# A change to a kernel

A Trainium2 kernel in Tile for eight cores. Each change is traced through the code before it is run; then its result is given, and at the end why.

## The inputs

From the reference program:

~~~python
kernel_name = 'mk_flamingo_gated_d1_seqx_r4_f0c29f'
~~~

The reference program's inputs, by name, type and shape, before any split over the cores:

~~~text
x: bfloat16 [64, 128, 512]
ctx_2048: bfloat16 [64, 128, 512]
g_xattn: bfloat16 [1]
g_ffn: bfloat16 [1]
L0_xattn_Wh: bfloat16 [4, 128, 128]
L0_xattn_wg_w: bfloat16 [512, 512]
L0_xattn_wo_w: bfloat16 [512, 512]
L0_xattn_gn_gamma: bfloat16 [512]
L0_xattn_gn_beta: bfloat16 [512]
L0_ffn_gate_w: bfloat16 [1408, 512]
L0_ffn_up_w: bfloat16 [1408, 512]
L0_ffn_down_w: bfloat16 [512, 1408]
L0_ffn_gate_s: bfloat16 [1408]
L0_ffn_up_s: bfloat16 [1408]
L0_ffn_down_s: bfloat16 [512]
~~~

## The kernel

This version passes the check below.

~~~python
import contextlib
import numpy as np
import ml_dtypes
from concourse import mybir
BF = mybir.dt.bfloat16
F32 = mybir.dt.float32
ALU = mybir.AluOpType
ACT = mybir.ActivationFunctionType
G8 = [list(range(8))]
NB = 8
H = 4
NJ = 11
FS = 704
def input_shard_spec():
    r = ("core_a", "core_b", "hbm")
    return {
        "x": (r, None, None),
        "ctx_2048": (r, None, None),
        "L0_ffn_gate_w": (r, None),
        "L0_ffn_up_w": (r, None),
        "L0_ffn_down_w": (r, None),
        "L0_ffn_gate_s": (r,),
        "L0_ffn_up_s": (r,),
        "L0_ffn_down_s": (r,),
    }
def _decay_T():
    gam = 1.0 - 2.0 ** (-5.0 - np.arange(H, dtype=np.float64))
    idx = np.arange(128, dtype=np.float64)
    expo = idx[None, :] - idx[:, None]
    d = np.where(expo[None] <= 0, gam[:, None, None] ** np.minimum(expo[None], 0.0), 0.0)
    dn = d / np.sqrt(d.sum(axis=-1))[:, None, :]
    dn = dn / np.sqrt(128.0)
    return np.ascontiguousarray(dn.transpose(2, 0, 1).reshape(128, H * 128)).astype(np.float32)
LAT = 0.3
class Buf:
    def __init__(self, pool, make):
        self.pool, self.make, self.t = pool, make, None
        self.users = 0
    def __call__(self):
        if self.t is None:
            self.t = self.make()
        return self.t
class Plan:
    def __init__(self):
        self.ops, self.writers, self.free = [], {}, {}
    def pool(self, name, n):
        self.free[name] = n
    def add(self, eng, dur, fn, r=(), w=(), prio=0.0, bufs=(), lag=0.0):
        deps = set()
        for t in r:
            deps.update(self.writers.get(t, ()))
        i = len(self.ops)
        for t in w:
            self.writers.setdefault(t, []).append(i)
        for b in bufs:
            b.users += 1
        self.ops.append((eng, dur, fn, sorted(deps), prio, list(bufs), lag))
        return i
    def emit(self):
        n = len(self.ops)
        finish, owned, left = {}, set(), {}
        for op in self.ops:
            for b in op[5]:
                left[b] = b.users
        waiting = set(range(n))
        busy, running, order, t = {}, [], [], 0.0
        releases = []
        while waiting or running:
            for e in [e for e in running if e[0] <= t + 1e-9]:
                running.remove(e)
                for b in self.ops[e[1]][5]:
                    left[b] -= 1
                    if left[b] == 0:
                        releases.append((t + LAT, b.pool))
            for x in [x for x in releases if x[0] <= t + 1e-9]:
                releases.remove(x)
                self.free[x[1]] += 1
            nxt = [e[0] for e in running] + [x[0] for x in releases]
            ready = []
            for i in waiting:
                eng, dur, fn, deps, prio, bufs, lag = self.ops[i]
                at, ok = 0.0, True
                for d in deps:
                    if d not in finish:
                        ok = False
                        break
                    f = finish[d] + (0.02 if self.ops[d][0] == eng else LAT)
                    at = max(at, f)
                if not ok:
                    continue
                if at > t + 1e-9:
                    nxt.append(at)
                    continue
                ready.append((prio, i))
            ready.sort()
            for prio, i in ready:
                eng, dur, fn, deps, _, bufs, lag = self.ops[i]
                if busy.get(eng, 0.0) > t + 1e-9:
                    nxt.append(busy[eng])
                    continue
                need = {}
                for b in bufs:
                    if b not in owned:
                        need[b.pool] = need.get(b.pool, 0) + 1
                if any(self.free[p] < c for p, c in need.items()):
                    continue
                for b in bufs:
                    if b not in owned:
                        owned.add(b)
                        self.free[b.pool] -= 1
                busy[eng] = t + dur
                finish[i] = t + dur + lag
                running.append((t + dur + lag, i))
                nxt += [t + dur, t + dur + lag]
                waiting.discard(i)
                order.append(i)
            nxt = [x for x in nxt if x > t + 1e-9]
            if not nxt:
                assert not waiting, "no progress"
                break
            t = min(nxt)
        self.times = (finish, order)
        for i in order:
            self.ops[i][2]()
def kernel(tc, ins, outs):
    nc = tc.nc
    out = outs[0]
    pe, dve, act, pool_e = nc.tensor, nc.vector, nc.scalar, nc.gpsimd
    ET = mybir.EngineType
    pl = Plan()
    add = pl.add
    ident_d = nc.inline_tensor(np.eye(128, dtype=np.float32).astype(ml_dtypes.bfloat16), name="ident_c")
    decay_d = nc.inline_tensor(_decay_T(), name="decay_c")
    with tc.sbuf_pool(name="sb", bufs=1) as P, tc.sbuf_pool(name="wk", bufs=2) as WK, \
            tc.psum_pool(name="psa", bufs=4) as PS, tc.psum_pool(name="psf", bufs=4) as PSF, \
            contextlib.ExitStack() as stack:
        pl.pool("ps", 4)
        pl.pool("pf", 4)
        def ps_buf(dt=F32):
            return Buf("ps", lambda: PS.tile([128, 512 if dt == F32 else 1024], dt, name="ps", tag="ps"))
        def pf_buf(dt=F32):
            return Buf("pf", lambda: PSF.tile([128, 512 if dt == F32 else 1024], dt, name="pf", tag="pf"))
        def wk_buf(shape, dt, tag, bufs):
            pl.free.setdefault(tag, bufs)
            return Buf(tag, lambda: WK.tile(shape, dt, name=tag, tag=tag, bufs=bufs))
        ident = P.tile([128, 128], BF, name="ident")
        X = P.tile([128, NB, 512], BF, name="X")
        C = P.tile([128, NB, 512], BF, name="C", tag="cv")
        wh = P.tile([128, H, 128], BF, name="wh")
        x_in, c_in = ins["x"], ins["ctx_2048"]
        nload = [0]
        def load(dst, src, kb, tok):
            nload[0] += 1
            add("SP", 0.06 + kb / 330.0, lambda: nc.sync.dma_start(out=dst, in_=src), w=[tok], prio=nload[0], lag=2.0)
        load(X[:, 0, :], x_in[0], 131, ("X", 0))
        load(C[:, 0, :], c_in[0], 131, ("C", 0))
        load(ident[:], ident_d[:, :], 33, "ident")
        load(wh[:], ins["L0_xattn_Wh"].rearrange("h d e -> d h e"), 131, "wh")
        for b in range(1, NB):
            load(X[:, b, :], x_in[b], 131, ("X", b))
            load(C[:, b, :], c_in[b], 131, ("C", b))
        decay = P.tile([128, H * 128], F32, name="decay")
        wg = P.tile([128, 4, 512], BF, name="wg")
        wo = P.tile([128, 4, 512], BF, name="wo")
        gw, uw, dw = ins["L0_ffn_gate_w"], ins["L0_ffn_up_w"], ins["L0_ffn_down_w"]
        gn = P.tile([128, 2, 512], BF, name="gn")
        un = P.tile([128, 2, 512], BF, name="un")
        dn = P.tile([64, 1408], BF, name="dn")
        gsc = P.tile([128, 2], BF, name="gsc")
        usc = P.tile([128, 2], BF, name="usc")
        dsc = P.tile([64, 1], BF, name="dsc")
        load(decay[:], decay_d[:, :], 262, "decay")
        for w, (src, t, s, ts) in enumerate(((gw, gn, ins["L0_ffn_gate_s"], gsc), (uw, un, ins["L0_ffn_up_s"], usc))):
            load(t[:, 0, :], src[0:128, :], 131, ("wn", w))
            load(t[:48, 1, :], src[128:176, :], 50, ("wn", w))
            load(ts[:, 0:1], s[0:128].unsqueeze(1), 5, ("wn", w))
            load(ts[:48, 1:2], s[128:176].unsqueeze(1), 5, ("wn", w))
            if w == 0:
                load(wg[:], ins["L0_xattn_wg_w"].rearrange("(k p) e -> p k e", p=128), 524, "wg")
        load(dn[:], dw[:, :], 180, ("wn", 2))
        load(dsc[:], ins["L0_ffn_down_s"][0:64].unsqueeze(1), 5, ("wn", 2))
        gb = P.tile([8, 128], BF, name="gb")
        load(gb[0:4, :], ins["L0_xattn_gn_gamma"].rearrange("(k p) -> k p", p=128), 5, "gb")
        load(gb[4:8, :], ins["L0_xattn_gn_beta"].rearrange("(k p) -> k p", p=128), 5, "gb")
        tg0 = P.tile([128, 2], BF, name="tg0")
        load(tg0[:, 0:1], ins["g_xattn"][:].partition_broadcast(128), 5, "tg0")
        load(tg0[:, 1:2], ins["g_ffn"][:].partition_broadcast(128), 5, "tg0")
        load(wo[:], ins["L0_xattn_wo_w"].rearrange("(k p) e -> p k e", p=128), 524, "wo")
        nhalf = P.tile([128, 8], F32, name="nhalf")
        warm = P.tile([128, 1], F32, name="warm")
        tg = P.tile([128, 2], F32, name="tg")
        add("POOL", 0.1, lambda: pool_e.memset(nhalf[:], -0.5), w=["nhalf"], prio=-100)
        add("ACT", 1.5, lambda: act.activation(warm[:], nhalf[:, 0:1], ACT.Silu), r=["nhalf"], prio=-100)
        recv = P.tile([128, 8, 64], BF, name="recv")
        AT = P.tile([128, H * 128], BF, name="AT")
        walls = [P.tile([128, 8, FS], BF, name="wall%d" % w) for w in range(3)]
        part = P.tile([128, H * 128], BF, name="part")
        stack.enter_context(tc.manual_schedule(engines={ET.PE, ET.DVE, ET.Activation, ET.Pool, ET.SP}))
        ccs = contextlib.ExitStack()
        cc0 = ccs.enter_context(tc.collective(
            replica_groups=G8, shared_outs=[recv[:], AT[:]] + [w[:] for w in walls], sems=5))
        def copy(eng, dst, src):
            return act.copy(dst, src) if eng == "ACT" else dve.tensor_copy(dst, src)
        whT = P.tile([128, H, 128], BF, name="whT")
        G = P.tile([128, H, 128], BF, name="G")
        tpw, gps = ps_buf(BF), ps_buf()
        def f():
            for h in range(H):
                pe.transpose(tpw()[:, h * 128:(h + 1) * 128], wh[:, h, :], ident[:])
        add("PE", 0.5, f, r=["wh", "ident"], w=["tpw"], prio=-50, bufs=[tpw])
        add("ACT", 0.5, lambda: act.copy(whT[:].rearrange("p h d -> p (h d)"), tpw()[:, 0:512]), r=["tpw"], w=["whT"], prio=-50, bufs=[tpw])
        def f():
            for h in range(H):
                pe.matmul(gps()[:, h * 128:(h + 1) * 128], whT[:, h, :], whT[:, h, :], start=True, stop=True)
        add("PE", 0.5, f, r=["whT"], w=["gps"], prio=-50, bufs=[gps])
        add("ACT", 0.5, lambda: act.copy(G[:].rearrange("p h d -> p (h d)"), gps()[:]), r=["gps"], w=["G"], prio=-50, bufs=[gps])
        def ln_ops(key, src, toks, eps, prio, bufs=()):
            mv = P.tile([128, 2], F32, name="mv_%s_%d" % key)
            rr = P.tile([128, 1], F32, name="rr_%s_%d" % key)
            def f():
                st = WK.tile([128, 6], F32, name="st", tag="st", bufs=2)
                vv = WK.tile([128, 1], F32, name="vv", tag="vv", bufs=3)
                dve.bn_stats(st[:], src())
                dve.bn_aggr(mv[:], st[:])
                dve.tensor_scalar(vv[:], mv[:, 1:2], eps, None, op0=ALU.add)
                hold[key] = vv
            add("DVE", 0.85, f, r=toks, w=[("mv",) + key], prio=prio, bufs=bufs)
            add("POOL", 0.6, lambda: pool_e.tensor_tensor(rr[:], hold[key][:], nhalf[:, 0:1], ALU.pow),
                r=[("mv",) + key, "nhalf"], w=[("rr",) + key], prio=prio)
            return mv, rr
        hold = {}
        xnT = P.tile([128, 4, NB, 128], BF, name="xnT")
        kT = P.tile([128, 4, NB, 128], BF, name="kT")
        kgT = P.tile([128, NB, H, 128], BF, name="kgT", tag="xg")
        sc = pf_buf()
        V = None
        sb_V = {}
        def get_V():
            if "V" not in sb_V:
                sb_V["V"] = P.tile([128, NB, 512], BF, name="V", tag="cv")
            return sb_V["V"]
        WT = P.tile([128, 4, NB * 128], BF, name="WT")
        for b in range(NB):
            def cchain(b=b):
                tpc, pkg = ps_buf(BF), ps_buf()
                def f():
                    for k in range(4):
                        pe.transpose(tpc()[:, k * 128:(k + 1) * 128], C[:, b, k * 128:(k + 1) * 128], ident[:])
                add("PE", 0.25, f, r=[("C", b), "ident"], w=[("tpc", b), "Cdone"], prio=b, bufs=[tpc])
                add("ACT", 0.48, lambda: act.copy(kT[:, :, b, :], tpc()[:, 0:512].rearrange("p (k s) -> p k s", k=4)),
                    r=[("tpc", b)], w=[("kT", b)], prio=b, bufs=[tpc])
                def f():
                    for h in range(H):
                        pe.matmul(pkg()[:, h * 128:(h + 1) * 128], G[:, h, :], kT[:, h, b, :], start=True, stop=True)
                add("PE", 0.25, f, r=[("kT", b), "G"], w=[("pkg", b)], prio=b, bufs=[pkg])
                add("ACT", 0.5, lambda: act.copy(kgT[:, b].rearrange("p h s -> p (h s)"), pkg()[:]),
                    r=[("pkg", b)], w=[("kgT", b)], prio=b, bufs=[pkg])
            def xchain(b=b):
                mv, rr = ln_ops(("l1", b), lambda: X[:, b, :], [("X", b)], 1e-5, b)
                xn, tpx = wk_buf([128, 512], BF, "xn", 2), ps_buf(BF)
                add("DVE", 0.33, lambda: dve.tensor_scalar(xn()[:], X[:, b, :], mv[:, 0:1], rr[:], op0=ALU.subtract, op1=ALU.mult),
                    r=[("rr", "l1", b)], w=[("xn", b)], prio=b - 0.5, bufs=[xn])
                def f():
                    for k in range(4):
                        pe.transpose(tpx()[:, k * 128:(k + 1) * 128], xn()[:, k * 128:(k + 1) * 128], ident[:])
                add("PE", 0.25, f, r=[("xn", b), "ident"], w=[("tpx", b)], prio=b - 0.5, bufs=[xn, tpx])
                add("DVE", 0.32, lambda: dve.tensor_copy(xnT[:, :, b, :], tpx()[:, 0:512].rearrange("p (k s) -> p k s", k=4)),
                    r=[("tpx", b)], w=[("xnT", b)], prio=b - 0.5, bufs=[tpx])
                def f():
                    for h in range(H):
                        pe.matmul(sc()[:, h * 128:(h + 1) * 128], kgT[:, b, h, :], xnT[:, h, b, :],
                                  start=(b == 0 and h == 0), stop=(b == NB - 1), skip_group_check=True)
                add("PE", 0.25, f, r=[("kgT", b), ("xnT", b), "sc"], w=["sc"], prio=b - 0.5, bufs=[sc])
            xchain()
            cchain()
        add("DVE", 0.65, lambda: dve.tensor_tensor(part[:], sc()[:], decay[:], ALU.mult), r=["sc", "decay"], w=["part", "kgdone"], prio=-20, bufs=[sc])
        def bcast(dst, src, sem, **kw):
            n = cc0.remote_dma_broadcast_einops(dst, src, remote_sem=cc0.sems[sem], **kw)
            cc0.wait_inc(cc0.sems[sem], n, acquire=[dst])
        add("POOL", 0.3, lambda: bcast(recv[:], part[:], 0, rearrange="R p (S c) -> S p R c", sizes={"c": 64}),
            r=["part"], w=["recv"], prio=-20, lag=1.1)
        pa = ps_buf()
        Ab = P.tile([128, 64], BF, name="Ab")
        Am = P.tile([128, 64], BF, name="Am")
        def f():
            for r in range(8):
                pe.matmul(pa()[:, 0:64], ident[:], recv[:, r, :], start=(r == 0), stop=(r == 7))
        add("PE", 0.3, f, r=["recv"], w=["pa"], prio=-20, bufs=[pa])
        add("ACT", 0.25, lambda: act.activation(Ab[:], pa()[:, 0:64], ACT.Abs), r=["pa"], w=["Ab"], prio=-20, bufs=[pa])
        add("DVE", 0.1, lambda: dve.tensor_scalar(Am[:], Ab[:], 1.0, None, op0=ALU.max), r=["Ab"], w=["Am"], prio=-20)
        add("POOL", 0.3, lambda: bcast(AT[:].rearrange("p (r c) -> p r c", r=8), Am[:], 1, repeat="R p c -> S p R c"),
            r=["Am"], w=["AT", "ATs"], prio=-20, lag=1.1)
        wst = [P.tile([128, FS], BF, name="wst%d" % w) for w in range(3)]
        dps = P.tile([64, 1408], BF, name="dps")
        net = ["ATs"]
        def share(w, prio):
            def f():
                bcast(walls[w][:], wst[w][:], 2 + w, repeat="R p f -> S p R f")
            prev = "ATs" if w == 0 else ("trig", w - 1)
            add("POOL", 0.3, f, r=[("wst", w), prev], w=[("trig", w)], prio=-19 + 0.1 * w)
            add("NET", 4.4, lambda: None, r=[("trig", w)], w=[("wall", w)], prio=w)
        for w, t, ts in ((0, gn, gsc), (1, un, usc)):
            def prep(w=w, t=t, ts=ts):
                sct, tp = wk_buf([128, 2, 512], BF, "wsc", 2), ps_buf(BF)
                def f():
                    dve.tensor_scalar(sct()[:, 0, :], t[:, 0, :], ts[:, 0:1], None, op0=ALU.mult)
                    dve.tensor_scalar(sct()[:48, 1, :], t[:48, 1, :], ts[:48, 1:2], None, op0=ALU.mult)
                add("DVE", 0.65, f, r=[("wn", w)], w=[("wsc", w)], prio=8.2 + w, bufs=[sct])
                def f():
                    tv = tp()[:, 0:FS].rearrange("p (k c) -> p k c", k=4)
                    for k in range(4):
                        pe.transpose(tv[:, k, 0:128], sct()[:, 0, k * 128:(k + 1) * 128], ident[:])
                        pe.transpose(tv[:, k, 128:176], sct()[:48, 1, k * 128:(k + 1) * 128], ident[:48, :48])
                add("PE", 0.5, f, r=[("wsc", w)], w=[("wtp", w)], prio=8.2 + w, bufs=[sct, tp])
                add("ACT", 0.7, lambda: act.copy(wst[w][:], tp()[:, 0:FS]), r=[("wtp", w)], w=[("wst", w)], prio=8.2 + w, bufs=[tp])
            prep()
            share(w, 0)
        def f():
            dnv = dn[:].rearrange("p (r c) -> p r c", r=8)
            dve.tensor_scalar(dps[:, 0:1024].rearrange("p (r c) -> p r c", r=8), dnv[:, :, 0:128], dsc[:, 0:1], None, op0=ALU.mult)
            dve.tensor_scalar(dps[:, 1024:1408].rearrange("p (r c) -> p r c", r=8), dnv[:, :, 128:176], dsc[:, 0:1], None, op0=ALU.mult)
        add("DVE", 1.0, f, r=[("wn", 2)], w=[("wsc", 2)], prio=10.2)
        tpd = ps_buf(BF)
        def f():
            for j in range(NJ):
                pe.transpose(tpd()[:, j * 64:(j + 1) * 64], dps[:, j * 128:(j + 1) * 128], ident[:64, :64])
        add("PE", 0.6, f, r=[("wsc", 2)], w=[("wtp", 2)], prio=10.2, bufs=[tpd])
        add("ACT", 0.7, lambda: act.copy(wst[2][:], tpd()[:, 0:FS]), r=[("wtp", 2)], w=[("wst", 2)], prio=10.2, bufs=[tpd])
        share(2, 0)
        tpg = ps_buf(BF)
        gbT = P.tile([128, 8], F32, name="gbT")
        add("PE", 0.1, lambda: pe.transpose(tpg()[:, 0:8], gb[:], ident[:8, :8]), r=["gb", "ident"], w=["tpg"], prio=11, bufs=[tpg])
        add("DVE", 0.1, lambda: dve.tensor_copy(gbT[:], tpg()[:, 0:8]), r=["tpg"], w=["gbT"], prio=11, bufs=[tpg])
        add("ACT", 0.25, lambda: act.activation(tg[:], tg0[:], ACT.Tanh), r=["tg0"], w=["tg"], prio=11)
        for b in range(NB):
            def vchain(b=b):
                pv = pf_buf()
                e = "ACT" if b % 2 else "DVE"
                def f():
                    for h in range(H):
                        pe.matmul(pv()[:, h * 128:(h + 1) * 128], kT[:, h, b, :], wh[:, h, :], start=True, stop=True)
                add("PE", 0.25, f, r=[("kT", b), "Cdone"], w=[("pv", b)], prio=8.1 + 0.5 * b, bufs=[pv])
                add(e, 0.6, lambda: copy(e, get_V()[:, b, :], pv()[:]), r=[("pv", b)], w=[("V", b)], prio=8.1 + 0.5 * b, bufs=[pv])
            vchain()
        for q in range(2):
            for e in range(4):
                def wchain(q=q, e=e):
                    pw = pf_buf()
                    def f():
                        for k in range(4):
                            pe.matmul(pw()[:], wg[:, k, e * 128:(e + 1) * 128], xnT[:, k, 4 * q:4 * q + 4, :], start=(k == 0), stop=(k == 3))
                    add("PE", 1.0, f, r=["wg"] + [("xnT", 4 * q + i) for i in range(4)], w=[("pw", q, e)], prio=10 + 4 * q, bufs=[pw])
                    add("ACT", 0.5, lambda: act.activation(WT[:, e, q * 512:(q + 1) * 512], pw()[:], ACT.Relu),
                        r=[("pw", q, e)], w=[("WT", q)], prio=10 + 4 * q, bufs=[pw])
                wchain()
        lf = P.tile([128, 2, 4, 8, 48], BF, name="lf")
        for w in range(2):
            def lchain(w=w):
                def f():
                    dve.tensor_copy(lf[:, w], walls[w][:].rearrange("p r (k c) -> p k r c", k=4)[:, :, :, 128:176])
                add("DVE", 0.9, f, r=[("wall", w)], w=[("lf", w)], prio=18)
            lchain()
        def w_block(w, k, j):
            if j < 8:
                return walls[w][:, j, k * 176:k * 176 + 128]
            q = 128 * (j - 8)
            return lf[:, w, k, :, :].rearrange("p r c -> p (r c)")[:, q:q + 128]
        x1 = P.tile([128, NB, 512], F32, name="x1")
        sb_x = {}
        def get_xn2T():
            if 0 not in sb_x:
                sb_x[0] = P.tile([128, 4, NB, 128], BF, name="xn2T", tag="xg")
            return sb_x[0]
        def attn_tail(b):
            pr = 20 + 10 * b - 15
            if b == 0:
                pr = -10
            po, tp, pw, tp2 = ps_buf(), ps_buf(BF), ps_buf(), ps_buf(BF)
            yn, yT, wy = [wk_buf([128, 512], BF, nm, 2) for nm in ("yn", "yT", "wy")]
            xn = wk_buf([128, 512], BF, "xn", 2)
            nm = P.tile([128, 1], F32, name="nm%d" % b)
            def f():
                for h in range(H):
                    pe.matmul(po()[:, h * 128:(h + 1) * 128], AT[:, h * 128:(h + 1) * 128], get_V()[:, b, h * 128:(h + 1) * 128], start=True, stop=True)
            add("PE", 0.27, f, r=["AT", ("V", b), ("wo_done", b - 2)], w=[("po", b)], prio=pr, bufs=[po])
            mv, rr = ln_ops(("o", b), lambda: po()[:], [("po", b)], 1e-3, pr, bufs=[po])
            add("DVE", 0.08, lambda: dve.scalar_tensor_tensor(nm[:], mv[:, 0:1], -1.0, rr[:], op0=ALU.mult, op1=ALU.mult),
                r=[("rr", "o", b)], w=[("nm", b)], prio=pr)
            add("ACT", 0.66, lambda: act.activation(yn()[:], po()[:], ACT.Identity, bias=nm[:], scale=rr[:]),
                r=[("nm", b)], w=[("yn", b)], prio=pr, bufs=[po, yn])
            def f():
                for k in range(4):
                    pe.transpose(tp()[:, k * 128:(k + 1) * 128], yn()[:, k * 128:(k + 1) * 128], ident[:])
            add("PE", 0.27, f, r=[("yn", b)], w=[("ytp", b)], prio=pr, bufs=[yn, tp])
            def f():
                for k in range(4):
                    act.activation(yT()[:, k * 128:(k + 1) * 128], tp()[:, k * 128:(k + 1) * 128], ACT.Identity,
                                   bias=gbT[:, 4 + k:5 + k], scale=gbT[:, k:k + 1])
            add("ACT", 1.1, f, r=[("ytp", b), "gbT"], w=[("yT", b)], prio=pr, bufs=[tp, yT])
            add("DVE", 0.33, lambda: dve.tensor_tensor(wy()[:].rearrange("p (k s) -> p k s", k=4), yT()[:].rearrange("p (k s) -> p k s", k=4),
                                                     WT[:, :, b * 128:(b + 1) * 128], ALU.mult),
                r=[("yT", b), ("WT", b // 4)], w=[("wy", b)], prio=pr, bufs=[yT, wy])
            def f():
                for k in range(4):
                    pe.matmul(pw()[:], wy()[:, k * 128:(k + 1) * 128], wo[:, k, :], start=(k == 0), stop=(k == 3))
            add("PE", 1.06, f, r=[("wy", b), "wo"], w=[("pwo", b), ("wo_done", b)], prio=pr, bufs=[wy, pw])
            add("DVE", 0.67, lambda: dve.scalar_tensor_tensor(x1[:, b, :], pw()[:], tg[:, 0:1], X[:, b, :], op0=ALU.mult, op1=ALU.add),
                r=[("pwo", b), "tg"], w=[("x1", b)], prio=pr, bufs=[pw])
            mv2, rr2 = ln_ops(("l2", b), lambda: x1[:, b, :], [("x1", b)], 1e-5, pr)
            add("DVE", 0.33, lambda: dve.tensor_scalar(xn()[:], x1[:, b, :], mv2[:, 0:1], rr2[:], op0=ALU.subtract, op1=ALU.mult),
                r=[("rr", "l2", b)], w=[("xn2", b)], prio=pr, bufs=[xn])
            def f():
                for k in range(4):
                    pe.transpose(tp2()[:, k * 128:(k + 1) * 128], xn()[:, k * 128:(k + 1) * 128], ident[:])
            add("PE", 0.27, f, r=[("xn2", b)], w=[("xtp", b)], prio=pr, bufs=[xn, tp2])
            add("DVE", 0.32, lambda: dve.tensor_copy(get_xn2T()[:, :, b, :], tp2()[:, 0:512].rearrange("p (k s) -> p k s", k=4)),
                r=[("xtp", b), "kgdone"], w=[("xn2T", b)], prio=pr, bufs=[tp2])
        def ffn(b):
            pr = 20 + 10 * b
            hd = wk_buf([128, 12, 128], BF, "hd", 3)
            for g in range(6):
                def group(g=g):
                    js = [2 * g, 2 * g + 1] if g < 5 else [10]
                    n = len(js) * 128
                    p = pf_buf()
                    sg = wk_buf([128, 256], BF, "sg", 3)
                    def f():
                        for w in range(2):
                            for i, j in enumerate(js):
                                for k in range(4):
                                    pe.matmul(p()[:, w * 256 + i * 128:w * 256 + (i + 1) * 128], w_block(w, k, j), get_xn2T()[:, k, b, :], start=(k == 0), stop=(k == 3))
                    add("PE", 0.53 * len(js), f, r=[("xn2T", b)] + ([("wall", 0), ("wall", 1)] if g < 4 else [("lf", 0), ("lf", 1)]),
                        w=[("pgu", b, g)], prio=pr + 0.1 * g, bufs=[p, hd])
                    add("ACT", 0.36, lambda: act.activation(sg()[:, 0:n], p()[:, 0:n], ACT.Silu), r=[("pgu", b, g)], w=[("sg", b, g)],
                        prio=pr + 0.1 * g, bufs=[p, sg])
                    add("DVE", 0.34, lambda: dve.tensor_tensor(hd()[:, 2 * g:2 * g + len(js), :].rearrange("p j s -> p (j s)"), p()[:, 256:256 + n], sg()[:, 0:n], ALU.mult),
                        r=[("sg", b, g)], w=[("hd", b)], prio=pr + 0.1 * g, bufs=[p, sg, hd])
                group()
            nh = 2 if b == NB - 1 else 1
            nc_ = 512 // nh
            for c in range(nh):
                def down(c=c):
                    p, ob, rx = pf_buf(), wk_buf([128, 512 // nh], BF, "ob%d" % nh, 2), wk_buf([128, 8, 512 // nh], BF, "rx%d" % nh, 3 if nh == 1 else 2)
                    cs = slice(c * nc_, (c + 1) * nc_)
                    def f():
                        for j in range(NJ):
                            pe.matmul(p()[:, 0:nc_], hd()[:, j, :], walls[2][:, c * 8 // nh:(c + 1) * 8 // nh, j * 64:(j + 1) * 64], start=(j == 0), stop=(j == NJ - 1))
                    add("PE", 2.93 / nh, f, r=[("hd", b), ("wall", 2)], w=[("pd", b, c)], prio=pr + 0.7, bufs=[p, hd])
                    add("DVE", 0.67 / nh, lambda: dve.scalar_tensor_tensor(ob()[:], p()[:, 0:nc_], tg[:, 1:2], x1[:, b, cs], op0=ALU.mult, op1=ALU.add),
                        r=[("pd", b, c)], w=[("ob", b, c)], prio=pr - 5, bufs=[p, ob])
                    def f():
                        with tc.collective(replica_groups=G8, shared_outs=[rx()[:]], sems=1) as cc:
                            n = cc.remote_dma_broadcast_einops(rx()[:], ob()[:], remote_sem=cc.sems[0], repeat="R p f -> S p R f")
                            cc.wait_inc(cc.sems[0], n, acquire=[rx()[:]])
                    add("POOL", 1.0, f, r=[("ob", b, c), ("trig", 2), "closed"], w=[("rx", b, c)], prio=pr, bufs=[ob, rx], lag=3.5 / nh)
                    add("SP", 3.3 / nh, lambda: nc.sync.dma_start(out=ov[b][:, :, cs], in_=rx()[:]), r=[("rx", b, c)], w=[], prio=1000 + b, bufs=[rx], lag=2.0)
                down()
        ov = out[:, :, :].rearrange("(r b) p d -> b p r d", b=NB)
        add("POOL", 0.01, lambda: cc_close(), r=[("trig", 2)], w=["closed"], prio=-10)
        def cc_close():
            ccs.close()
        for b in range(NB):
            attn_tail(b)
            ffn(b)
        pl.emit()
~~~

## The check

Each version is built for the chip and then run in the instruction-level simulator with its race detector on. The run must end, and the outputs must be finite and agree with the reference within bounds. A version can fail by a data race, a semaphore race, a deadlock, NaN or inf, wrong values, a read of memory that it has not written, or a refusal by the build. The simulator fills memory that was never written with NaN and refuses most reads of bytes that still belong to an earlier tile. Tile gives a tile its slot at its first write; tiles of one tag take their slots in the order in which the code first writes them, while other ready work may be reordered; a deadlock over slots is found when the kernel is built. The race detector takes semaphore waits and drains, with what follows from them, as order. Queue order serves between TensorE's matmuls and transposes, except in the row-tile case below; on another engine it does not order a compute instruction's write after an earlier compute instruction's read, whatever the distance. It also counts as data races, when nothing orders them, two engines on one PSUM bank and 32-partition quadrant, reads included; two matmuls from different row tiles of one tiling mode into one bank and quadrant; and two Pool instructions in which different Q7 cores both read or both write the same 16 partitions, the cores being counted from each operand's start partition. A wait on an engine's compute instruction covers its earlier compute instructions. Most reads of SBUF or PSUM bytes last written under another tensor's name are refused, padding included.

## Change 1, to the kernel above

~~~diff
--- before.py
+++ after.py
@@ -1,4 +1,5 @@
 import contextlib
+import functools
 import numpy as np
 import ml_dtypes
 from concourse import mybir
@@ -31,7 +32,7 @@
     dn = d / np.sqrt(d.sum(axis=-1))[:, None, :]
     dn = dn / np.sqrt(128.0)
     return np.ascontiguousarray(dn.transpose(2, 0, 1).reshape(128, H * 128)).astype(np.float32)
-LAT = 0.3
+LAT = 0.22
 class Buf:
     def __init__(self, pool, make):
         self.pool, self.make, self.t = pool, make, None
@@ -43,11 +44,13 @@
 class Plan:
     def __init__(self):
         self.ops, self.writers, self.free = [], {}, {}
+        self.loose = {"sc"} | {("wo_done", -i) for i in (1, 2)} | {("pw", q, e) for q in range(2) for e in range(4)}
     def pool(self, name, n):
         self.free[name] = n
     def add(self, eng, dur, fn, r=(), w=(), prio=0.0, bufs=(), lag=0.0):
         deps = set()
         for t in r:
+            assert t in self.writers or t in self.loose, t
             deps.update(self.writers.get(t, ()))
         i = len(self.ops)
         for t in w:
@@ -84,7 +87,7 @@
                     if d not in finish:
                         ok = False
                         break
-                    f = finish[d] + (0.02 if self.ops[d][0] == eng else LAT)
+                    f = finish[d] + ((0.13 if eng == "DVE" else 0.03) if self.ops[d][0] == eng else LAT)
                     at = max(at, f)
                 if not ok:
                     continue
@@ -151,14 +154,23 @@
         nload = [0]
         def load(dst, src, kb, tok):
             nload[0] += 1
-            add("SP", 0.06 + kb / 330.0, lambda: nc.sync.dma_start(out=dst, in_=src), w=[tok], prio=nload[0], lag=2.0)
-        load(X[:, 0, :], x_in[0], 131, ("X", 0))
-        load(C[:, 0, :], c_in[0], 131, ("C", 0))
-        load(ident[:], ident_d[:, :], 33, "ident")
-        load(wh[:], ins["L0_xattn_Wh"].rearrange("h d e -> d h e"), 131, "wh")
-        for b in range(1, NB):
+            add("SP", 0.06 + kb / 330.0, lambda: nc.sync.dma_start(out=dst, in_=src), w=[tok], prio=nload[0], lag=0.9)
+        def load_x(b):
             load(X[:, b, :], x_in[b], 131, ("X", b))
+        def load_c(b):
             load(C[:, b, :], c_in[b], 131, ("C", b))
+        add("SP", 1.1, lambda: None, prio=-1)
+        load_x(0)
+        load_c(0)
+        load(ident[:], ident_d[:, :], 60, "ident")
+        load_x(1)
+        load(wh[:], ins["L0_xattn_Wh"].rearrange("h d e -> d h e"), 240, "wh")
+        load_x(2)
+        load_c(1)
+        for b in range(3, NB):
+            load_x(b)
+            load_c(b - 1)
+        load_c(NB - 1)
         decay = P.tile([128, H * 128], F32, name="decay")
         wg = P.tile([128, 4, 512], BF, name="wg")
         wo = P.tile([128, 4, 512], BF, name="wo")
@@ -166,19 +178,18 @@
         gn = P.tile([128, 2, 512], BF, name="gn")
         un = P.tile([128, 2, 512], BF, name="un")
         dn = P.tile([64, 1408], BF, name="dn")
-        gsc = P.tile([128, 2], BF, name="gsc")
-        usc = P.tile([128, 2], BF, name="usc")
-        dsc = P.tile([64, 1], BF, name="dsc")
+        gsc = P.tile([128, 176], BF, name="gsc")
+        usc = P.tile([128, 176], BF, name="usc")
+        dsc = P.tile([128, 64], BF, name="dsc")
         load(decay[:], decay_d[:, :], 262, "decay")
         for w, (src, t, s, ts) in enumerate(((gw, gn, ins["L0_ffn_gate_s"], gsc), (uw, un, ins["L0_ffn_up_s"], usc))):
             load(t[:, 0, :], src[0:128, :], 131, ("wn", w))
             load(t[:48, 1, :], src[128:176, :], 50, ("wn", w))
-            load(ts[:, 0:1], s[0:128].unsqueeze(1), 5, ("wn", w))
-            load(ts[:48, 1:2], s[128:176].unsqueeze(1), 5, ("wn", w))
+            load(ts[:], s[:].partition_broadcast(128), 60, ("wn", w))
             if w == 0:
                 load(wg[:], ins["L0_xattn_wg_w"].rearrange("(k p) e -> p k e", p=128), 524, "wg")
         load(dn[:], dw[:, :], 180, ("wn", 2))
-        load(dsc[:], ins["L0_ffn_down_s"][0:64].unsqueeze(1), 5, ("wn", 2))
+        load(dsc[:], ins["L0_ffn_down_s"][:].partition_broadcast(128), 30, ("wn", 2))
         gb = P.tile([8, 128], BF, name="gb")
         load(gb[0:4, :], ins["L0_xattn_gn_gamma"].rearrange("(k p) -> k p", p=128), 5, "gb")
         load(gb[4:8, :], ins["L0_xattn_gn_beta"].rearrange("(k p) -> k p", p=128), 5, "gb")
@@ -217,18 +228,16 @@
         def ln_ops(key, src, toks, eps, prio, bufs=()):
             mv = P.tile([128, 2], F32, name="mv_%s_%d" % key)
             rr = P.tile([128, 1], F32, name="rr_%s_%d" % key)
-            def f():
-                st = WK.tile([128, 6], F32, name="st", tag="st", bufs=2)
-                vv = WK.tile([128, 1], F32, name="vv", tag="vv", bufs=3)
-                dve.bn_stats(st[:], src())
-                dve.bn_aggr(mv[:], st[:])
-                dve.tensor_scalar(vv[:], mv[:, 1:2], eps, None, op0=ALU.add)
-                hold[key] = vv
-            add("DVE", 0.85, f, r=toks, w=[("mv",) + key], prio=prio, bufs=bufs)
-            add("POOL", 0.6, lambda: pool_e.tensor_tensor(rr[:], hold[key][:], nhalf[:, 0:1], ALU.pow),
-                r=[("mv",) + key, "nhalf"], w=[("rr",) + key], prio=prio)
+            st = P.tile([128, 6], F32, name="st_%s_%d" % key)
+            add("DVE", 0.6, lambda: dve.bn_stats(st[:], src()), r=toks, w=[("st",) + key], prio=prio, bufs=bufs)
+            add("DVE", 0.075, lambda: dve.bn_aggr(mv[:], st[:]), r=[("st",) + key], w=[("mv",) + key], prio=prio)
+            vv = P.tile([128, 1], F32, name="vv_%s_%d" % key)
+            def f():
+                pool_e.tensor_scalar(vv[:], mv[:, 1:2], eps, None, op0=ALU.add)
+                pool_e.tensor_tensor(rr[:], vv[:], nhalf[:, 0:1], ALU.pow)
+            add("POOL", 0.75, f,
+                r=[("mv",) + key], w=[("rr",) + key], prio=prio)
             return mv, rr
-        hold = {}
         xnT = P.tile([128, 4, NB, 128], BF, name="xnT")
         kT = P.tile([128, 4, NB, 128], BF, name="kT")
         kgT = P.tile([128, NB, H, 128], BF, name="kgT", tag="xg")
@@ -271,8 +280,8 @@
                         pe.matmul(sc()[:, h * 128:(h + 1) * 128], kgT[:, b, h, :], xnT[:, h, b, :],
                                   start=(b == 0 and h == 0), stop=(b == NB - 1), skip_group_check=True)
                 add("PE", 0.25, f, r=[("kgT", b), ("xnT", b), "sc"], w=["sc"], prio=b - 0.5, bufs=[sc])
+            cchain()
             xchain()
-            cchain()
         add("DVE", 0.65, lambda: dve.tensor_tensor(part[:], sc()[:], decay[:], ALU.mult), r=["sc", "decay"], w=["part", "kgdone"], prio=-20, bufs=[sc])
         def bcast(dst, src, sem, **kw):
             n = cc0.remote_dma_broadcast_einops(dst, src, remote_sem=cc0.sems[sem], **kw)
@@ -280,52 +289,47 @@
         add("POOL", 0.3, lambda: bcast(recv[:], part[:], 0, rearrange="R p (S c) -> S p R c", sizes={"c": 64}),
             r=["part"], w=["recv"], prio=-20, lag=1.1)
         pa = ps_buf()
-        Ab = P.tile([128, 64], BF, name="Ab")
+        Ab = P.tile([128, 64], F32, name="Ab")
         Am = P.tile([128, 64], BF, name="Am")
         def f():
             for r in range(8):
                 pe.matmul(pa()[:, 0:64], ident[:], recv[:, r, :], start=(r == 0), stop=(r == 7))
         add("PE", 0.3, f, r=["recv"], w=["pa"], prio=-20, bufs=[pa])
-        add("ACT", 0.25, lambda: act.activation(Ab[:], pa()[:, 0:64], ACT.Abs), r=["pa"], w=["Ab"], prio=-20, bufs=[pa])
-        add("DVE", 0.1, lambda: dve.tensor_scalar(Am[:], Ab[:], 1.0, None, op0=ALU.max), r=["Ab"], w=["Am"], prio=-20)
+        def f():
+            dve.tensor_scalar(Ab[:], pa()[:, 0:64], -1.0, 1.0, op0=ALU.mult, op1=ALU.max)
+            dve.tensor_tensor(Am[:], Ab[:], pa()[:, 0:64], ALU.max)
+        add("DVE", 0.35, f, r=["pa"], w=["Am"], prio=-20, bufs=[pa])
         add("POOL", 0.3, lambda: bcast(AT[:].rearrange("p (r c) -> p r c", r=8), Am[:], 1, repeat="R p c -> S p R c"),
             r=["Am"], w=["AT", "ATs"], prio=-20, lag=1.1)
         wst = [P.tile([128, FS], BF, name="wst%d" % w) for w in range(3)]
-        dps = P.tile([64, 1408], BF, name="dps")
-        net = ["ATs"]
         def share(w, prio):
             def f():
                 bcast(walls[w][:], wst[w][:], 2 + w, repeat="R p f -> S p R f")
             prev = "ATs" if w == 0 else ("trig", w - 1)
             add("POOL", 0.3, f, r=[("wst", w), prev], w=[("trig", w)], prio=-19 + 0.1 * w)
-            add("NET", 4.4, lambda: None, r=[("trig", w)], w=[("wall", w)], prio=w)
+            add("NET", 4.0, lambda: None, r=[("trig", w)], w=[("wall", w)], prio=w, lag=0.6)
         for w, t, ts in ((0, gn, gsc), (1, un, usc)):
             def prep(w=w, t=t, ts=ts):
-                sct, tp = wk_buf([128, 2, 512], BF, "wsc", 2), ps_buf(BF)
-                def f():
-                    dve.tensor_scalar(sct()[:, 0, :], t[:, 0, :], ts[:, 0:1], None, op0=ALU.mult)
-                    dve.tensor_scalar(sct()[:48, 1, :], t[:48, 1, :], ts[:48, 1:2], None, op0=ALU.mult)
-                add("DVE", 0.65, f, r=[("wn", w)], w=[("wsc", w)], prio=8.2 + w, bufs=[sct])
+                tp = ps_buf(BF)
                 def f():
                     tv = tp()[:, 0:FS].rearrange("p (k c) -> p k c", k=4)
                     for k in range(4):
-                        pe.transpose(tv[:, k, 0:128], sct()[:, 0, k * 128:(k + 1) * 128], ident[:])
-                        pe.transpose(tv[:, k, 128:176], sct()[:48, 1, k * 128:(k + 1) * 128], ident[:48, :48])
-                add("PE", 0.5, f, r=[("wsc", w)], w=[("wtp", w)], prio=8.2 + w, bufs=[sct, tp])
-                add("ACT", 0.7, lambda: act.copy(wst[w][:], tp()[:, 0:FS]), r=[("wtp", w)], w=[("wst", w)], prio=8.2 + w, bufs=[tp])
+                        pe.transpose(tv[:, k, 0:128], t[:, 0, k * 128:(k + 1) * 128], ident[:])
+                        pe.transpose(tv[:, k, 128:176], t[:48, 1, k * 128:(k + 1) * 128], ident[:48, :48])
+                add("PE", 0.5, f, r=[("wn", w)], w=[("wtp", w)], prio=8.2 + w, bufs=[tp])
+                add("DVE", 0.65, lambda: dve.tensor_tensor(wst[w][:].rearrange("p (c k) -> p k c", k=4), tp()[:, 0:FS].rearrange("p (k c) -> p k c", k=4),
+                                                           ts[:].unsqueeze(1).to_broadcast([128, 4, 176]), ALU.mult),
+                    r=[("wtp", w)], w=[("wst", w)], prio=8.2 + w, bufs=[tp])
             prep()
             share(w, 0)
-        def f():
-            dnv = dn[:].rearrange("p (r c) -> p r c", r=8)
-            dve.tensor_scalar(dps[:, 0:1024].rearrange("p (r c) -> p r c", r=8), dnv[:, :, 0:128], dsc[:, 0:1], None, op0=ALU.mult)
-            dve.tensor_scalar(dps[:, 1024:1408].rearrange("p (r c) -> p r c", r=8), dnv[:, :, 128:176], dsc[:, 0:1], None, op0=ALU.mult)
-        add("DVE", 1.0, f, r=[("wn", 2)], w=[("wsc", 2)], prio=10.2)
         tpd = ps_buf(BF)
         def f():
             for j in range(NJ):
-                pe.transpose(tpd()[:, j * 64:(j + 1) * 64], dps[:, j * 128:(j + 1) * 128], ident[:64, :64])
-        add("PE", 0.6, f, r=[("wsc", 2)], w=[("wtp", 2)], prio=10.2, bufs=[tpd])
-        add("ACT", 0.7, lambda: act.copy(wst[2][:], tpd()[:, 0:FS]), r=[("wtp", 2)], w=[("wst", 2)], prio=10.2, bufs=[tpd])
+                pe.transpose(tpd()[:, j * 64:(j + 1) * 64], dn[:, j * 128:(j + 1) * 128], ident[:64, :64])
+        add("PE", 0.6, f, r=[("wn", 2)], w=[("wtp", 2)], prio=10.2, bufs=[tpd])
+        add("DVE", 0.65, lambda: dve.tensor_tensor(wst[2][:].rearrange("p (j c) -> p j c", j=NJ), tpd()[:, 0:FS].rearrange("p (j c) -> p j c", j=NJ),
+                                                   dsc[:].unsqueeze(1).to_broadcast([128, NJ, 64]), ALU.mult),
+            r=[("wtp", 2)], w=[("wst", 2)], prio=10.2, bufs=[tpd])
         share(2, 0)
         tpg = ps_buf(BF)
         gbT = P.tile([128, 8], F32, name="gbT")
@@ -335,7 +339,7 @@
         for b in range(NB):
             def vchain(b=b):
                 pv = pf_buf()
-                e = "ACT" if b % 2 else "DVE"
+                e = "ACT"
                 def f():
                     for h in range(H):
                         pe.matmul(pv()[:, h * 128:(h + 1) * 128], kT[:, h, b, :], wh[:, h, :], start=True, stop=True)
@@ -346,25 +350,16 @@
             for e in range(4):
                 def wchain(q=q, e=e):
                     pw = pf_buf()
-                    def f():
-                        for k in range(4):
+                    def f(k0):
+                        for k in (k0, k0 + 1):
                             pe.matmul(pw()[:], wg[:, k, e * 128:(e + 1) * 128], xnT[:, k, 4 * q:4 * q + 4, :], start=(k == 0), stop=(k == 3))
-                    add("PE", 1.0, f, r=["wg"] + [("xnT", 4 * q + i) for i in range(4)], w=[("pw", q, e)], prio=10 + 4 * q, bufs=[pw])
+                    for k0 in (0, 2):
+                        add("PE", 0.53, functools.partial(f, k0), r=["wg", ("pw", q, e)] + [("xnT", 4 * q + i) for i in range(4)], w=[("pw", q, e)], prio=10 + 4 * q - 0.1 * k0, bufs=[pw])
                     add("ACT", 0.5, lambda: act.activation(WT[:, e, q * 512:(q + 1) * 512], pw()[:], ACT.Relu),
                         r=[("pw", q, e)], w=[("WT", q)], prio=10 + 4 * q, bufs=[pw])
                 wchain()
-        lf = P.tile([128, 2, 4, 8, 48], BF, name="lf")
-        for w in range(2):
-            def lchain(w=w):
-                def f():
-                    dve.tensor_copy(lf[:, w], walls[w][:].rearrange("p r (k c) -> p k r c", k=4)[:, :, :, 128:176])
-                add("DVE", 0.9, f, r=[("wall", w)], w=[("lf", w)], prio=18)
-            lchain()
         def w_block(w, k, j):
-            if j < 8:
-                return walls[w][:, j, k * 176:k * 176 + 128]
-            q = 128 * (j - 8)
-            return lf[:, w, k, :, :].rearrange("p r c -> p (r c)")[:, q:q + 128]
+            return walls[w][:].rearrange("p r (c k) -> p k (r c)", k=4)[:, k, j * 128:(j + 1) * 128]
         x1 = P.tile([128, NB, 512], F32, name="x1")
         sb_x = {}
         def get_xn2T():
@@ -384,19 +379,30 @@
                     pe.matmul(po()[:, h * 128:(h + 1) * 128], AT[:, h * 128:(h + 1) * 128], get_V()[:, b, h * 128:(h + 1) * 128], start=True, stop=True)
             add("PE", 0.27, f, r=["AT", ("V", b), ("wo_done", b - 2)], w=[("po", b)], prio=pr, bufs=[po])
             mv, rr = ln_ops(("o", b), lambda: po()[:], [("po", b)], 1e-3, pr, bufs=[po])
-            add("DVE", 0.08, lambda: dve.scalar_tensor_tensor(nm[:], mv[:, 0:1], -1.0, rr[:], op0=ALU.mult, op1=ALU.mult),
-                r=[("rr", "o", b)], w=[("nm", b)], prio=pr)
-            add("ACT", 0.66, lambda: act.activation(yn()[:], po()[:], ACT.Identity, bias=nm[:], scale=rr[:]),
-                r=[("nm", b)], w=[("yn", b)], prio=pr, bufs=[po, yn])
+            if b < 2:
+                add("DVE", 0.63, lambda: dve.tensor_scalar(yn()[:], po()[:], mv[:, 0:1], rr[:], op0=ALU.subtract, op1=ALU.mult),
+                    r=[("rr", "o", b)], w=[("yn", b)], prio=pr, bufs=[po, yn])
+            else:
+                add("DVE", 0.08, lambda: dve.scalar_tensor_tensor(nm[:], mv[:, 0:1], -1.0, rr[:], op0=ALU.mult, op1=ALU.mult),
+                    r=[("rr", "o", b)], w=[("nm", b)], prio=pr)
+                add("ACT", 0.66, lambda: act.activation(yn()[:], po()[:], ACT.Identity, bias=nm[:], scale=rr[:]),
+                    r=[("nm", b)], w=[("yn", b)], prio=pr, bufs=[po, yn])
             def f():
                 for k in range(4):
                     pe.transpose(tp()[:, k * 128:(k + 1) * 128], yn()[:, k * 128:(k + 1) * 128], ident[:])
             add("PE", 0.27, f, r=[("yn", b)], w=[("ytp", b)], prio=pr, bufs=[yn, tp])
-            def f():
-                for k in range(4):
+            na = 2 if b < 2 else 4
+            def f():
+                for k in range(na):
                     act.activation(yT()[:, k * 128:(k + 1) * 128], tp()[:, k * 128:(k + 1) * 128], ACT.Identity,
                                    bias=gbT[:, 4 + k:5 + k], scale=gbT[:, k:k + 1])
-            add("ACT", 1.1, f, r=[("ytp", b), "gbT"], w=[("yT", b)], prio=pr, bufs=[tp, yT])
+            add("ACT", 0.345 * na, f, r=[("ytp", b), "gbT"], w=[("yT", b)], prio=pr, bufs=[tp, yT])
+            if na < 4:
+                def f():
+                    for k in range(na, 4):
+                        dve.tensor_scalar(yT()[:, k * 128:(k + 1) * 128], tp()[:, k * 128:(k + 1) * 128], gbT[:, k:k + 1], gbT[:, 4 + k:5 + k],
+                                          op0=ALU.mult, op1=ALU.add)
+                add("DVE", 0.4, f, r=[("ytp", b), "gbT"], w=[("yT", b)], prio=pr, bufs=[tp, yT])
             add("DVE", 0.33, lambda: dve.tensor_tensor(wy()[:].rearrange("p (k s) -> p k s", k=4), yT()[:].rearrange("p (k s) -> p k s", k=4),
                                                      WT[:, :, b * 128:(b + 1) * 128], ALU.mult),
                 r=[("yT", b), ("WT", b // 4)], w=[("wy", b)], prio=pr, bufs=[yT, wy])
@@ -407,7 +413,7 @@
             add("DVE", 0.67, lambda: dve.scalar_tensor_tensor(x1[:, b, :], pw()[:], tg[:, 0:1], X[:, b, :], op0=ALU.mult, op1=ALU.add),
                 r=[("pwo", b), "tg"], w=[("x1", b)], prio=pr, bufs=[pw])
             mv2, rr2 = ln_ops(("l2", b), lambda: x1[:, b, :], [("x1", b)], 1e-5, pr)
-            add("DVE", 0.33, lambda: dve.tensor_scalar(xn()[:], x1[:, b, :], mv2[:, 0:1], rr2[:], op0=ALU.subtract, op1=ALU.mult),
+            add("DVE", 0.46, lambda: dve.tensor_scalar(xn()[:], x1[:, b, :], mv2[:, 0:1], rr2[:], op0=ALU.subtract, op1=ALU.mult),
                 r=[("rr", "l2", b)], w=[("xn2", b)], prio=pr, bufs=[xn])
             def f():
                 for k in range(4):
@@ -429,37 +435,55 @@
                             for i, j in enumerate(js):
                                 for k in range(4):
                                     pe.matmul(p()[:, w * 256 + i * 128:w * 256 + (i + 1) * 128], w_block(w, k, j), get_xn2T()[:, k, b, :], start=(k == 0), stop=(k == 3))
-                    add("PE", 0.53 * len(js), f, r=[("xn2T", b)] + ([("wall", 0), ("wall", 1)] if g < 4 else [("lf", 0), ("lf", 1)]),
+                    add("PE", 0.53 * len(js), f, r=[("xn2T", b)] + [("wall", 0), ("wall", 1)],
                         w=[("pgu", b, g)], prio=pr + 0.1 * g, bufs=[p, hd])
                     add("ACT", 0.36, lambda: act.activation(sg()[:, 0:n], p()[:, 0:n], ACT.Silu), r=[("pgu", b, g)], w=[("sg", b, g)],
                         prio=pr + 0.1 * g, bufs=[p, sg])
                     add("DVE", 0.34, lambda: dve.tensor_tensor(hd()[:, 2 * g:2 * g + len(js), :].rearrange("p j s -> p (j s)"), p()[:, 256:256 + n], sg()[:, 0:n], ALU.mult),
                         r=[("sg", b, g)], w=[("hd", b)], prio=pr + 0.1 * g, bufs=[p, sg, hd])
                 group()
-            nh = 2 if b == NB - 1 else 1
-            nc_ = 512 // nh
-            for c in range(nh):
-                def down(c=c):
-                    p, ob, rx = pf_buf(), wk_buf([128, 512 // nh], BF, "ob%d" % nh, 2), wk_buf([128, 8, 512 // nh], BF, "rx%d" % nh, 3 if nh == 1 else 2)
-                    cs = slice(c * nc_, (c + 1) * nc_)
+            pieces = [(0, 512)] if b < NB - 2 else ([(0, 256), (256, 256)] if b == NB - 2 else [(0, 256), (256, 128), (384, 128)])
+            for c, (c0, cn) in enumerate(pieces):
+                def down(c=c, c0=c0, cn=cn):
+                    p, ob, rx = pf_buf(), wk_buf([128, cn], BF, "ob%d" % cn, 2), wk_buf([128, 8, cn], BF, "rx%d" % cn, 3 if cn == 256 else 2)
+                    cs = slice(c0, c0 + cn)
                     def f():
                         for j in range(NJ):
-                            pe.matmul(p()[:, 0:nc_], hd()[:, j, :], walls[2][:, c * 8 // nh:(c + 1) * 8 // nh, j * 64:(j + 1) * 64], start=(j == 0), stop=(j == NJ - 1))
-                    add("PE", 2.93 / nh, f, r=[("hd", b), ("wall", 2)], w=[("pd", b, c)], prio=pr + 0.7, bufs=[p, hd])
-                    add("DVE", 0.67 / nh, lambda: dve.scalar_tensor_tensor(ob()[:], p()[:, 0:nc_], tg[:, 1:2], x1[:, b, cs], op0=ALU.mult, op1=ALU.add),
+                            pe.matmul(p()[:, 0:cn], hd()[:, j, :], walls[2][:, c0 // 64:(c0 + cn) // 64, j * 64:(j + 1) * 64], start=(j == 0), stop=(j == NJ - 1))
+                    add("PE", 2.93 * cn / 512, f, r=[("hd", b), ("wall", 2)], w=[("pd", b, c)], prio=pr - 2 + 0.1 * c, bufs=[p, hd])
+                    add("DVE", 0.67 * cn / 512 + 0.06, lambda: dve.scalar_tensor_tensor(ob()[:], p()[:, 0:cn], tg[:, 1:2], x1[:, b, cs], op0=ALU.mult, op1=ALU.add),
                         r=[("pd", b, c)], w=[("ob", b, c)], prio=pr - 5, bufs=[p, ob])
-                    def f():
-                        with tc.collective(replica_groups=G8, shared_outs=[rx()[:]], sems=1) as cc:
-                            n = cc.remote_dma_broadcast_einops(rx()[:], ob()[:], remote_sem=cc.sems[0], repeat="R p f -> S p R f")
-                            cc.wait_inc(cc.sems[0], n, acquire=[rx()[:]])
-                    add("POOL", 1.0, f, r=[("ob", b, c), ("trig", 2), "closed"], w=[("rx", b, c)], prio=pr, bufs=[ob, rx], lag=3.5 / nh)
-                    add("SP", 3.3 / nh, lambda: nc.sync.dma_start(out=ov[b][:, :, cs], in_=rx()[:]), r=[("rx", b, c)], w=[], prio=1000 + b, bufs=[rx], lag=2.0)
+                    if b < NB - 2:
+                        def f():
+                            with tc.collective(replica_groups=G8, shared_outs=[rx()[:]], sems=1) as cc:
+                                n = cc.remote_dma_broadcast_einops(rx()[:], ob()[:], remote_sem=cc.sems[0], repeat="R p f -> S p R f")
+                                cc.wait_inc(cc.sems[0], n, acquire=[rx()[:]])
+                        add("POOL", 0.8, f, r=[("ob", b, c), ("trig", 2), "closed"], w=[("rx", b, c), "sent"], prio=pr, bufs=[ob, rx], lag=3.5)
+                    else:
+                        i = len(last)
+                        last.append(rx)
+                        def f():
+                            cc = last_cc()
+                            n = cc.remote_dma_broadcast_einops(rx()[:], ob()[:], remote_sem=cc.sems[i], repeat="R p f -> S p R f")
+                            cc.wait_inc(cc.sems[i], n, acquire=[rx()[:]])
+                        add("POOL", 0.3, f, r=[("ob", b, c), "opened"], w=[("rx", b, c)], prio=pr + i, bufs=[ob, rx], lag=3.5 * cn / 512 + 0.4)
+                    add("SP", 3.3 * cn / 512, lambda: nc.sync.dma_start(out=ov[b][:, :, cs], in_=rx()[:]), r=[("rx", b, c)], w=[], prio=1000 + b, bufs=[rx], lag=2.0)
                 down()
+        last, lcc = [], []
+        def last_cc():
+            return lcc[0]
         ov = out[:, :, :].rearrange("(r b) p d -> b p r d", b=NB)
         add("POOL", 0.01, lambda: cc_close(), r=[("trig", 2)], w=["closed"], prio=-10)
         def cc_close():
             ccs.close()
+        closer = contextlib.ExitStack()
+        def open_last():
+            lcc.append(closer.enter_context(tc.collective(replica_groups=G8, shared_outs=[b()[:] for b in last], sems=len(last))))
         for b in range(NB):
             attn_tail(b)
+            if b == NB - 2:
+                add("POOL", 0.3, open_last, r=["sent"], w=["opened"], prio=1)
             ffn(b)
         pl.emit()
+        for x in lcc:
+            closer.close()
~~~

### Trace

1. Hunks in order.
 - `LAT`, the same-engine lags and the load lag change; `Plan.add` gains an assert over `self.loose`.
 - Loads are reordered. `gsc`/`usc` become [128,176] and `dsc` becomes [128,64], loaded by `partition_broadcast`.
 - `ln_ops` is split into three ops with own `st`, `mv`, `vv`; the eps add moves to Pool; the `"nhalf"` token is dropped.
 - `cchain()` now precedes `xchain()`.
 - `Ab` becomes F32, and the absolute value becomes two DVE ops.
 - Weights are transposed raw and scaled on evacuation; the wall layout becomes `(c k)`; `lf`, `dps` and `wsc` go.
 - V copies all go to ACT; `wchain` is split into two halves.
 - For b<2, `yn` moves to DVE and `yT` is shared by ACT and DVE.
 - Output pieces become 512, 256 or 128 wide; b=6,7 share one late collective of five semaphores.

2. The new assert: does any read name lack a writer? The first `"sc"`, `("wo_done",-2)`, `("wo_done",-1)` and the first half of each `("pw",q,e)` are in `loose`. `("kgT",b)` is written by `cchain`, now added first. `"sent"` is written by ffn(0..5) before b=6 adds `open_last`; `"opened"` is added just before ffn(6). `"closed"` is added before the loop. Nothing trips. `last` and `lcc` are assigned before the final loop calls `ffn`, so the closures resolve.

3. Dropped `"nhalf"`: can `pow` read it unwritten? The memset is on Pool at prio -100 with no deps, so it is placed at t=0. Every `rr` op needs a DMA, `bn_stats` and `bn_aggr` first. The memset is emitted first, and Tile then tracks the read.
 In the Pool pair, `vv` is written and read on the same 128 partitions. Each core reads its own partitions, and all operands are SBUF tiles.

4. `sc` accumulation: b=0 h=0 has start, clearing the bank's bits; h=1..3 find clear bits and overwrite; b=1..7 add. Reading and writing `"sc"` chains the eight groups, and no other tile shares that bank. The `kgT` read now has a real dependency, so its writer is emitted first.

5. Gate and up weights. `tp` holds column k*176+c with d=k*128+p on the partitions. Writes cover k*176..k*176+175 for k=0..3, that is 704 columns, all read. Transposes have 128 and 48 elements at byte offsets 352k and 352k+256, multiples of 4, so pairs are aligned words.
 The scale is `ts[p,c]` broadcast over k, which is s[c], the scale of row c as before. It has one PSUM input and one SBUF input, and rounds once to bf16.
 `wst` then holds c*4+k. In `walls`, the strides are r: 704, c: 4, and 176*4=704, so `(r c)` is one dimension of 1408 with step 4. Block j=0 is features 0..127; j=1 starts at r=0, c=128 and runs into r=1; j=10 ends at 1280+127=1407. It is a stationary operand with one free step, partitions from dim 0, and in bounds.

6. Does down agree with the new feature order? `dn[:, j*128:(j+1)*128]` is now natural order, the same as `hd` block j. The product is scaled by `dsc[p,c]`, c being the output row, as the old per-partition scale was. Columns j*64+c are read as `walls[2][:, c0//64:(c0+cn)//64, j*64:(j+1)*64]`. For (256,128) that is ranks 4..5 and for (384,128) ranks 6..7, giving output columns 256..383 and 384..511. Values agree.

7. `Am`: max(max(-x,1),x)=max(|x|,1). The second op has one SBUF and one PSUM input. F32 `Ab` only removes a rounding that the max result took anyway.

8. `wchain`: the first half does k=0 (start) and k=1, the second k=2 and 3 (stop). The second reads the first's token, and the ReLU reads both. `partial(f,k0)` binds k0; `pw` stays owned between halves because `users` counts three ops. Other matmuls between the halves go to other banks.

9. b<2, `yT`: ACT reads `tp` columns 0..255 while DVE reads 256..511 of the same 2 KiB bank. The two plan ops have no token between them, so can they collide? Reads against reads raise a collision per the Trainium skill's PSUM page. Tile's bank tracker, however, serialises any same-bank pair of two engines within a tensor, whichever comes first in emission, and both belong to one tile. The semaphore is generated. The writes to `yT` are disjoint halves, and `wy` reads after both `("yT",b)` writers. `yn` on DVE uses fp32 pointer scalars `mv` and `rr`. `nm0` and `nm1` are never written or read.

10. Slots that share tags: `V` takes C's slot after `"Cdone"`, which lists all eight transposes. `xn2T` takes kgT's after `"kgdone"`. Both orders survive the new lags, since tokens rather than durations force them.

11. Plan progress. A `pf` slot is taken only when its PE op is ready; its consumers need `sg`, `hd` or `ob`, all freed downstream. `po(b)` waits on `wo_done(b-2)`, so at most two `po` hold `ps` slots while `tp` and `pw` need others. No closed cycle appears.

12. Late collective. `last` holds rx256 for (6,0), (6,1), (7,0) and rx128 for (7,1), (7,2). Slots are 3 for `rx256` and 2 for `rx128`, and neither tag is used earlier, so opening all five waits on no slot. `sems=len(last)` is evaluated at emission, giving 5; indices are 0..4, one transfer each, so within this collective no index is used by two sends of one core. Opening waits on `"sent"`, so the per-block collectives have closed; every send needs `"opened"`. Every core runs the same Pool order, so its entry and waits match.
 The SP stores are emitted before `closer.close()`, as reads of `recv` and `AT` occur inside `cc0` after `acquire`.

13. `ob256` has three users and two slots: piece (7,0) overwrites the slot of (6,0) while the collective is open. Does anything hold that DVE write until the outgoing DMA has read it? The broadcast is an access of the `ob` tile, and Tile's release depends on all accessors, so the write should wait. How the remote DMA reports local completion is not printed. The wait itself closes no cycle: (6,0)'s send depends on nothing in b=7's piece.

14. Space: rx was 24576+8192=32768 bytes and is 16384+12288+4096=32768. `ob` grows 512 bytes and the scales under 1 KiB. The statistics add about 1.5 KiB if each small tile takes 32 bytes. `lf` (6144), `dps` (2816) and `wsc` (4096) go. The total falls.

15. Weighing: no certain fault remains. The riskiest new access is the ACT/DVE pair on `tp`, closed by Tile's same-bank serialisation; next is the `ob256` reuse, closed by the release depending on all accessors. The forecast is that the version passes, with a small remainder for the reuse inside an open collective.

Verdict before the run: it passes the check (chance of passing: 77 in 100).

### Result

The version passed the check.

## Why change 1 passed

A near version read memory that it had not written, or went out of bounds:

~~~text
concourse.bass_interp.WorkerFailure: Worker process crashed during simulation: 1 (exit code 1), 2 (exit code 1), 3 (exit code 1), 4 (exit code 1), 5 (exit code 1), 6 (exit code 1), 8 (exit code 1)
Worker 1 raised RuntimeError: Attempt to read data for sbuf tensor kgT_139 (id: 34) accessed memory that's uninitialized
(The other workers' errors are in this exception's `raised`, and on stderr.)
~~~

From that version to this one:

~~~diff
--- before.py
+++ after.py
@@ -45,4 +45,5 @@
     def __init__(self):
         self.ops, self.writers, self.free = [], {}, {}
+        self.loose = {"sc"} | {("wo_done", -i) for i in (1, 2)} | {("pw", q, e) for q in range(2) for e in range(4)}
     def pool(self, name, n):
         self.free[name] = n
@@ -50,4 +51,5 @@
         deps = set()
         for t in r:
+            assert t in self.writers or t in self.loose, t
             deps.update(self.writers.get(t, ()))
         i = len(self.ops)
@@ -279,6 +281,6 @@
                                   start=(b == 0 and h == 0), stop=(b == NB - 1), skip_group_check=True)
                 add("PE", 0.25, f, r=[("kgT", b), ("xnT", b), "sc"], w=["sc"], prio=b - 0.5, bufs=[sc])
+            cchain()
             xchain()
-            cchain()
         add("DVE", 0.65, lambda: dve.tensor_tensor(part[:], sc()[:], decay[:], ALU.mult), r=["sc", "decay"], w=["part", "kgdone"], prio=-20, bufs=[sc])
         def bcast(dst, src, sem, **kw):
~~~

The plan takes a read's dependencies only from writers already added: `deps.update(self.writers.get(t, ()))`. A token whose writer comes later yields no dependency and no complaint.

The score matmul reads `("kgT", b)`, written by the ACT copy in `cchain`. In the near version `xchain()` ran first, so that edge was missing, and the plan could place the matmul on `kgT[:, b, h, :]` before the copy. Tile sees instructions in emission order, so a read emitted ahead of its write has nothing to wait for. The message names `kgT_139` as uninitialized, which fits; which block was read is not named.

With `cchain()` then `xchain()`, the writer is registered first and the edge exists. The added `assert t in self.writers or t in self.loose, t` refuses any other read of a token with no earlier writer, outside the listed exceptions; it checks for some writer, not for all.

The passing kernel also called `xchain()` first, with the same missing edge. There the plan's timings and order protected it, likely because X and C of a block were loaded in turn and the x chain's slower modelled DVE and Pool steps came before the score matmul. The change moved later X loads ahead of C and shortened the cross-engine and load lags (the same-engine lags grew). The rule comes from the code and the message.

On a chip. No chip run of this version is shown, and a pass in the simulator leaves that open.

The trace in hindsight. The forecast was right. Step 4 decided it: "The `kgT` read now has a real dependency, so its writer is emitted first"; step 2 found the same through the assert. Step 12 is false in "as reads of `recv` and `AT` occur inside `cc0` after `acquire`": `cc_close` needs only `("trig", 2)`, while `attn_tail` reads `AT` for every b, so nothing keeps those reads inside `cc0`, and the later ones likely come after it closes. Step 12's "its entry and waits match" speaks of waits by Pool order, but `wait_inc` executes nothing by default; later accesses of the acquired buffers wait. Step 13 rests on how the send guards `ob256`, which is not printed; the pass settles that for the checker only, as it does the shared bank read of step 9.

To carry over. Where a planner draws dependencies only from writers already added, check for each read token that its writer's `add` comes earlier in the code, above all when loads or modelled times change, since timing may have hidden a missing edge.
